# A change to a kernel

A Trainium2 kernel in Tile for eight cores. Each change is traced through the code before it is run; then its result is given, and at the end why.

## The inputs

From the reference program:

~~~python
kernel_name = 'mk_sandwich_d1_jaxref_r8_2f93e9'
_drawn_inputs = setup_float32
def setup_float32(seed: int=0):
    np.random.seed(seed)
    _w = jnp.asarray
    def _L0_attn_setup():
        import math
        import jax, jax.numpy as jnp
        import numpy as np
        N_HEAD = 16
        key = jax.random.key(0)
        k1, k2, k3, k4 = jax.random.split(key, 4)
        B, T, C, R = (4, 256, 128, 64)
        std = 0.02
        return {'hidden_states': jax.random.normal(k1, (B, T, C), dtype=jnp.float32), 'W_basis': jax.random.normal(k2, (R, C), dtype=jnp.float32) * std, 'W_v': jax.random.normal(k3, (C, C), dtype=jnp.float32) * std, 'b_v': jnp.zeros((C,), dtype=jnp.float32), 'W_o': jax.random.normal(k4, (C, C), dtype=jnp.float32) * std, 'b_o': jnp.zeros((C,), dtype=jnp.float32)}
    _L0_attn_in = _L0_attn_setup()
    def _L0_ffn_setup():
        import jax, jax.numpy as jnp
        import numpy as np
        D_IN, D_HID = (128, 512)
        def _ternary(key, shape):
            return jax.random.randint(key, shape, -1, 2).astype(jnp.float32)
        def _tlin(x, w, s):
            return jnp.einsum('bsi,oi->bso', x, w) * s
        key = jax.random.key(0)
        ks = jax.random.split(key, 12)
        inv = lambda fan: 1.0 / np.sqrt(fan).astype(np.float32)
        return {'x': jax.random.normal(ks[0], (4, 256, D_IN), dtype=jnp.float32), 'w1_w': _ternary(ks[1], (D_HID, D_IN)), 'w1_s': jax.random.uniform(ks[2], (D_HID,), dtype=jnp.float32) * inv(D_IN), 'w2_w': _ternary(ks[3], (D_HID, D_IN)), 'w2_s': jax.random.uniform(ks[4], (D_HID,), dtype=jnp.float32) * inv(D_IN), 'h1_w': _ternary(ks[5], (D_HID, D_HID)), 'h1_s': jax.random.uniform(ks[6], (D_HID,), dtype=jnp.float32) * inv(D_HID), 'h2_w': _ternary(ks[7], (D_HID, D_HID)), 'h2_s': jax.random.uniform(ks[8], (D_HID,), dtype=jnp.float32) * inv(D_HID), 'w3_w': _ternary(ks[9], (D_IN, D_HID)), 'w3_s': jax.random.uniform(ks[10], (D_IN,), dtype=jnp.float32) * inv(D_HID)}
    _L0_ffn_in = _L0_ffn_setup()
    _d = {'L0_attn_hidden_states': _L0_attn_in['hidden_states'], 'L0_attn_W_basis': _L0_attn_in['W_basis'], 'L0_attn_W_v': _L0_attn_in['W_v'], 'L0_attn_b_v': _L0_attn_in['b_v'], 'L0_attn_W_o': _L0_attn_in['W_o'], 'L0_attn_b_o': _L0_attn_in['b_o'], 'L0_ffn_w1_w': _L0_ffn_in['w1_w'], 'L0_ffn_w1_s': _L0_ffn_in['w1_s'], 'L0_ffn_w2_w': _L0_ffn_in['w2_w'], 'L0_ffn_w2_s': _L0_ffn_in['w2_s'], 'L0_ffn_h1_w': _L0_ffn_in['h1_w'], 'L0_ffn_h1_s': _L0_ffn_in['h1_s'], 'L0_ffn_h2_w': _L0_ffn_in['h2_w'], 'L0_ffn_h2_s': _L0_ffn_in['h2_s'], 'L0_ffn_w3_w': _L0_ffn_in['w3_w'], 'L0_ffn_w3_s': _L0_ffn_in['w3_s']}
    _x0 = _d['L0_attn_hidden_states']
    _d['L0_attn_hidden_states'] = jax.random.normal(jax.random.fold_in(jax.random.key(0), 1), (8, 1024, 128), dtype=_x0.dtype)
    del _x0
    return _d
def setup_float32(seed=0):
    import zlib
    import numpy as np
    out = dict(_drawn_inputs(seed))
    spreads = {'L0_attn_b_v': (0.0, 0.1), 'L0_attn_b_o': (0.0, 0.1)}
    factors = {}
    for name, (base, spread) in spreads.items():
        noise = np.random.default_rng([zlib.crc32(name.encode()), seed]).standard_normal(out[name].shape)
        drawn = base * np.exp(spread * noise) if base else spread * noise
        out[name] = jnp.asarray(drawn.astype(out[name].dtype))
    for name, factor in factors.items():
        out[name] = (out[name] * factor).astype(out[name].dtype)
    return out
def setup_inputs():
    return {k: jnp.asarray(v).astype(jnp.bfloat16) for k, v in setup_float32(0).items()}
~~~

## The kernel

This version passes the check below.

~~~python
import math
from contextlib import ExitStack
import concourse.bass as bass
import concourse.tile as tile
from concourse import mybir
from concourse.libnrt import PhysicalAddress, get_dma_mask_from_physical, logical_to_physical_core_id
BF = mybir.dt.bfloat16
F32 = mybir.dt.float32
I32 = mybir.dt.int32
ACT = mybir.ActivationFunctionType
ALU = mybir.AluOpType
AX = mybir.AxisListType
ENG = mybir.EngineType
EPS = 1e-5
NEG = -1e30
SAFE_SUM = 1e7
PIECES = [(0, 4), (4, 6), (6, 7), (7, 8)]
def input_shard_spec():
    rank = ("core_a", "core_b", "hbm")
    spec = {"L0_attn_hidden_states": (rank, None, None)}
    for nm in ("h1", "h2"):
        spec[f"L0_ffn_{nm}_w"] = (rank[1:], rank[0])
        spec[f"L0_ffn_{nm}_s"] = (rank[1:],)
    for nm in ("w1", "w2"):
        spec[f"L0_ffn_{nm}_w"] = (rank[1:], None)
        spec[f"L0_ffn_{nm}_s"] = (rank[1:],)
    return spec
def kernel(tc, ins, outs):
    nc = tc.nc
    x = ins["L0_attn_hidden_states"]
    out = outs[0]
    w = {k[3:]: v for k, v in ins.items()}
    with ExitStack() as es:
        const = es.enter_context(tc.tile_pool(name="const", bufs=1))
        work = es.enter_context(tc.tile_pool(name="work", bufs=4))
        small = es.enter_context(tc.tile_pool(name="small", bufs=8))
        psp = es.enter_context(tc.tile_pool(name="psp", bufs=8, space=bass.MemoryType.PSUM))
        dram = es.enter_context(tc.tile_pool(name="dram", bufs=1, space=bass.MemoryType.DRAM))
        es.enter_context(tc.manual_schedule(engines={ENG.PE, ENG.Activation, ENG.DVE, ENG.Pool, ENG.SP}))
        def bank(nm, shape, dt=F32):
            return psp.tile(shape, dt, name=nm, tag="ps")
        x_sb = const.tile([128, 8, 128], BF, name="x_sb")
        xv = x[0].rearrange("(t p) c -> p t c", p=128)
        wb = const.tile([64, 128], BF, name="wb")
        wo = const.tile([128, 128], BF, name="wo")
        wv = const.tile([128, 128], BF, name="wv")
        hn = const.tile([128, 2, 256], BF, name="hn")
        wn = const.tile([128, 2, 128], BF, name="wn")
        w3n = const.tile([128, 512], BF, name="w3n")
        scl = const.tile([128, 4], BF, name="scl")
        vec = {}
        def load_vec(nm, eng=nc.sync):
            vb = const.tile([128, 1], BF, name="vb_" + nm)
            eng.dma_start(out=vb[:], in_=w[nm][:].rearrange("(p t) -> p t", t=1))
            vec[nm] = vb
        nc.sync.dma_start(out=x_sb[:, 0:2, :], in_=xv[:, 0:2, :])
        nc.scalar.dma_start(out=wv[:], in_=w["attn_W_v"][:, :])
        nc.sync.dma_start(out=x_sb[:, 2:4, :], in_=xv[:, 2:4, :])
        nc.scalar.dma_start(out=wo[:], in_=w["attn_W_o"][:, :])
        nc.scalar.preload_act_table_set("natural_log_exp_and_others")
        load_vec("attn_b_v", nc.scalar)
        load_vec("attn_b_o", nc.scalar)
        nc.sync.dma_start(out=wb[:], in_=w["attn_W_basis"][:, :])
        nc.sync.dma_start(out=x_sb[:, 4:8, :], in_=xv[:, 4:8, :])
        for i, nm in enumerate(("ffn_h1", "ffn_h2", "ffn_w1", "ffn_w2")):
            nc.sync.dma_start(out=scl[:, i:i + 1], in_=w[nm + "_s"][:].rearrange("(p t) -> p t", t=1))
        for i, nm in enumerate(("ffn_h1", "ffn_h2", "ffn_w1", "ffn_w2")):
            nc.sync.dma_start(out=hn[:, i, :] if i < 2 else wn[:, i - 2, :], in_=w[nm + "_w"][:, :])
        load_vec("ffn_w3_s")
        nc.sync.dma_start(out=w3n[:], in_=w["ffn_w3_w"][:, :])
        mine = const.tile([128, 640], BF, name="mine")
        wall = const.tile([128, 8, 640], BF, name="wall")
        half = nc.scalar.partition_id() // 4
        recvs = [dram.tile([8, (b - a) * 128, 128], BF, name=f"recv{a}") for a, b in PIECES]
        cc = es.enter_context(tc.collective(replica_groups=[list(range(8))], shared_outs=[wall[:]] + [r[:] for r in recvs], sems=1 + len(PIECES)))
        warm = const.tile([128, 512], BF, name="warm")
        nc.vector.memset(warm[:], 0.0)
        ones = const.tile([128, 128], BF, name="ones")
        nc.vector.memset(ones[:], 1.0)
        neg = const.tile([128, 128], BF, name="neg")
        nc.vector.memset(neg[:], -1.0 / 128)
        epst = const.tile([128, 1], F32, name="epst")
        nc.vector.memset(epst[:], EPS)
        mhalf = const.tile([128, 2], F32, name="mhalf")
        nc.vector.memset(mhalf[:], -0.5)
        onef = const.tile([128, 1], F32, name="onef")
        nc.vector.memset(onef[:], 1.0)
        ident = const.tile([128, 128], BF, name="ident")
        nc.gpsimd.affine_select(out=ident[:], in_=ones[:], pattern=[[-1, 128]], compare_op=ALU.is_equal,
                                fill=0.0, base=0, channel_multiplier=1)
        cent = const.tile([128, 128], BF, name="cent")
        nc.gpsimd.affine_select(out=cent[:], in_=neg[:], pattern=[[-1, 128]], compare_op=ALU.not_equal,
                                fill=1.0 - 1.0 / 128, base=0, channel_multiplier=1)
        va = const.tile([128, 8, 130], BF, name="va")
        nc.gpsimd.memset(va[:, :, 128:129], 1.0)
        wps = bank("warmps", [128, 512])
        def keep_warm(n, cols=512):
            for _ in range(n):
                nc.tensor.matmul(wps[:, 0:cols], lhsT=warm[:, 0:128], rhs=warm[:, 0:cols], start=True, stop=True)
        keep_warm(5)
        xT = const.tile([128, 1024], BF, name="xT")
        LT = const.tile([64, 1024], BF, name="LT")
        mv0 = const.tile([128, 8, 2], F32, name="mv0")
        rs0 = const.tile([128, 8], F32, name="rs0")
        lvw = const.tile([128, 192], BF, name="lvw")
        dg = const.tile([128, 8, 128], BF, name="dg")
        def x_stats(t0, t1):
            sts = []
            for t in range(t0, t1):
                st = small.tile([128, 6], F32, name="st0")
                nc.vector.bn_stats(out=st[:], in_=x_sb[:, t, :])
                sts.append(st)
            for t in range(t0, t1):
                nc.vector.bn_aggr(out=mv0[:, t, :], in_=sts[t - t0][:])
        def x_rstd(c):
            d = rs0[:, c * 4:c * 4 + 4]
            nc.scalar.activation(out=d, in_=mv0[:, c * 4:c * 4 + 4, 1], func=ACT.Ln, bias=epst[:])
            nc.scalar.activation(out=d, in_=d, func=ACT.Exp, scale=-0.5)
        def x_diag(c):
            for t in range(c * 4, c * 4 + 4):
                nc.vector.tensor_scalar(out=dg[:, t, :], in0=ident[:], scalar1=rs0[:, t:t + 1], scalar2=None, op0=ALU.mult)
        def x_cols(t0, t1):
            ps = bank("xps", [128, 512])
            n = (t1 - t0) * 128
            for u, t in enumerate(range(t0, t1)):
                nc.tensor.matmul(ps[:, u * 128:(u + 1) * 128], lhsT=x_sb[:, t, :], rhs=dg[:, t, :], start=True, stop=True)
            nc.scalar.copy(xT[:, t0 * 128:t1 * 128], ps[:, 0:n])
        def latent(t0, t1):
            ps = bank("lps", [64, 512])
            n = (t1 - t0) * 128
            nc.tensor.matmul(ps[:, 0:n], lhsT=lvw[:, 0:64], rhs=xT[:, t0 * 128:t1 * 128], start=True, stop=True)
            nc.scalar.copy(LT[:, t0 * 128:t1 * 128], ps[:, 0:n])
        vps = [None, None]
        def values_mm(c):
            vps[c] = bank("vps", [128, 4, 128])
            for u in range(4):
                t = c * 4 + u
                nc.tensor.matmul(vps[c][:, u, :], lhsT=xT[:, t * 128:(t + 1) * 128], rhs=lvw[:, 64:192], start=True, stop=True)
        x_stats(0, 4)
        junk = const.tile([128, 128], BF, name="junk")
        nm = const.tile([128, 1], F32, name="negm")
        nc.scalar.activation(out=junk[:], in_=wv[:], func=ACT.Copy, scale=-1.0 / 128, accum_out=nm[:])
        wvc = const.tile([128, 128], BF, name="wvc")
        nc.scalar.activation(out=wvc[:], in_=wv[:], func=ACT.Identity, bias=nm[:])
        x_rstd(0)
        aps = bank("aps", [128, 512])
        wbps = bank("wbps", [128, 512])
        woT = const.tile([128, 128], BF, name="woT")
        wbT = const.tile([128, 64], BF, name="wbT")
        nc.tensor.matmul(wbps[:, 0:64], lhsT=wb[:], rhs=ident[0:64, 0:64], start=True, stop=True)
        nc.tensor.matmul(aps[:, 0:128], lhsT=wo[:], rhs=cent[:], start=True, stop=True)
        nc.vector.tensor_copy(wbT[:], wbps[:, 0:64])
        nc.scalar.copy(woT[:], aps[:, 0:128])
        nc.tensor.matmul(wbps[:, 64:128], lhsT=cent[:], rhs=wbT[:], start=True, stop=True)
        nc.vector.tensor_copy(lvw[:, 0:64], wbps[:, 64:128])
        x_diag(0)
        nc.tensor.matmul(aps[:, 128:256], lhsT=wvc[:], rhs=woT[:], start=True, stop=True)
        nc.scalar.copy(lvw[:, 64:192], aps[:, 128:256])
        keep_warm(1, 128)
        bias = const.tile([128, 128], F32, name="bias")
        def bias_row():
            nc.tensor.matmul(aps[:, 256:384], lhsT=vec["attn_b_v"][:].to_broadcast([128, 128]), rhs=woT[:], start=True, stop=False)
            nc.tensor.matmul(aps[:, 256:384], lhsT=vec["attn_b_o"][:].to_broadcast([128, 128]), rhs=cent[:], start=False, stop=True)
            nc.vector.tensor_copy(bias[:], aps[:, 256:384])
        def values(c):
            q = slice(c * 4, c * 4 + 4)
            nc.vector.tensor_tensor(out=va[:, q, 0:128], in0=vps[c][:], in1=bias[:].unsqueeze(1).to_broadcast([128, 4, 128]), op=ALU.add)
        dsc = const.tile([128, 4, 128], BF, name="dsc")
        dw3 = const.tile([128, 128], BF, name="dw3")
        w3T = const.tile([128, 4, 128], BF, name="w3T")
        act, dve = nc.scalar.copy, nc.vector.tensor_copy
        def scale_diag():
            nc.gpsimd.tensor_tensor(out=dsc[:], in0=ident[:].unsqueeze(1).to_broadcast([128, 4, 128]),
                                    in1=scl[:].unsqueeze(2).to_broadcast([128, 4, 128]), op=ALU.mult)
        def share_weights():
            ps = bank("wt", [128, 512])
            for i in range(2):
                for k in range(2):
                    nc.tensor.matmul(ps[:, (i * 2 + k) * 128:(i * 2 + k + 1) * 128], lhsT=hn[:, i, k * 128:(k + 1) * 128], rhs=dsc[:, i, :],
                                     start=True, stop=True)
            pw = bank("wtw", [128, 256])
            for i in range(2):
                nc.tensor.matmul(pw[:, i * 128:(i + 1) * 128], lhsT=wn[:, i, :], rhs=dsc[:, 2 + i, :], start=True, stop=True)
            nc.scalar.copy(mine[:, 0:512], ps[:])
            nc.scalar.copy(mine[:, 512:640], pw[:, bass.ds(half * 128, 128)])
            cc.remote_dma_broadcast_einops(wall[:], mine[:], remote_sem=cc.sems[0], repeat="R p f -> S p R f")
            cc.wait_inc(cc.sems[0], 16, acquire=[wall[:]])
        def hcols(layer, k, o):
            a = layer * 256 + (k % 2) * 128
            return wall[:, (k // 2) * 4 + o, a:a + 128]
        H1, H2 = 0, 1
        def prep_w3(e):
            ps = bank("w3p", [128, 4, 128])
            for i in range(4):
                nc.tensor.matmul(ps[:, i, :], lhsT=w3n[:, i * 128:(i + 1) * 128], rhs=dw3[:], start=True, stop=True)
            e(w3T[:], ps[:])
        pT = const.tile([128, 36 * 128], BF, name="pT")
        GROUPS = [[(0, 0, 1), (1, 0, 2)], [(2, 0, 3)], [(3, 0, 4)], [(4, 0, 4)], [(5, 0, 4)], [(4, 4, 5), (5, 4, 6)],
                  [(6, 0, 4)], [(7, 0, 4)], [(6, 4, 7)], [(7, 4, 8)]]
        pos = {}
        for grp in GROUPS:
            for j, i0, i1 in grp:
                for i in range(i0, i1):
                    pos[j, i] = len(pos) * 128
        def pblk(j, i, n=1):
            return pT[:, pos[j, i]:pos[j, i] + n * 128]
        xr = const.tile([128, 8, 128], BF, name="xr")
        xc = const.tile([128, 8, 128], BF, name="xc")
        xrc = const.tile([128, 8, 128], BF, name="xrc")
        xh = const.tile([128, 8, 128], BF, name="xh")
        xT2 = const.tile([128, 1024], BF, name="xT2")
        sall = const.tile([128, 8], F32, name="sall")
        hh = [const.tile([128, 4, 512], BF, name=f"hh{c}") for c in range(2)]
        ys = [None] * 4
        def lcol(t0, t1):
            return LT[:, t0 * 128:t1 * 128]
        def scores(gi):
            sk = bank("sk", [128, 512])
            n = 0
            for j, i0, i1 in GROUPS[gi]:
                for i in range(i0, i1):
                    nc.tensor.matmul(sk[:, n:n + 128], lhsT=lcol(i, i + 1), rhs=lcol(j, j + 1), start=True, stop=True)
                    n += 128
            j, i0, _ = GROUPS[gi][0]
            nc.scalar.activation(out=pblk(j, i0, n // 128), in_=sk[:, 0:n], func=ACT.Exp, scale=0.125)
        def masks(gi):
            for j, i0, i1 in GROUPS[gi]:
                if i1 == j + 1:
                    nc.gpsimd.affine_select(out=pblk(j, j), in_=pblk(j, j), pattern=[[1, 128]], compare_op=ALU.is_ge, fill=0.0, base=0,
                                            channel_multiplier=-1)
        def safe_scores(j, mq, mk):
            m2 = small.tile([128, 2], F32, name="m2")
            nb = (j + 4) // 4
            for b in range(nb):
                i0, i1 = b * 4, min(j + 1, b * 4 + 4)
                sq = bank("sq", [128, 512])
                n = (i1 - i0) * 128
                nc.tensor.matmul(sq[:, 0:n], lhsT=lcol(j, j + 1), rhs=lcol(i0, i1), start=True, stop=i1 <= j)
                if i1 == j + 1:
                    nc.tensor.matmul(sq[:, n - 128:n], lhsT=ident[:], rhs=mq[:], start=False, stop=True)
                nc.vector.tensor_reduce(out=m2[:, b:b + 1], in_=sq[:, 0:n], axis=AX.X, op=ALU.max, negate=True)
            if nb == 2:
                nc.vector.tensor_tensor(out=m2[:, 0:1], in0=m2[:, 0:1], in1=m2[:, 1:2], op=ALU.min)
            dm = work.tile([128, 128], BF, name="dm")
            nc.vector.tensor_scalar(out=dm[:], in0=ident[:], scalar1=m2[:, 0:1], scalar2=None, op0=ALU.mult)
            for b in range(nb):
                i0, i1 = b * 4, min(j + 1, b * 4 + 4)
                sk = bank("sks", [128, 512])
                n = (i1 - i0) * 128
                for i in range(i0, i1):
                    sl = sk[:, (i - i0) * 128:(i - i0 + 1) * 128]
                    nc.tensor.matmul(sl, lhsT=lcol(i, i + 1), rhs=lcol(j, j + 1), start=True, stop=False)
                    nc.tensor.matmul(sl, lhsT=ones[:], rhs=dm[:], start=False, stop=i != j)
                    if i == j:
                        nc.tensor.matmul(sl, lhsT=ident[:], rhs=mk[:], start=False, stop=True)
                nc.scalar.activation(out=pblk(j, i0, i1 - i0), in_=sk[:, 0:n], func=ACT.Exp, scale=0.125)
        def attend(pr):
            if ys[pr] is None:
                ys[pr] = bank("y", [128, 2, 129])
            for u in range(2):
                j = pr * 2 + u
                for i in range(j + 1):
                    nc.tensor.matmul(ys[pr][:, u, :], lhsT=pblk(j, i), rhs=va[:, i, 0:129], start=i == 0, stop=i == j)
        def sums(pr):
            nc.vector.tensor_copy(sall[:, pr * 2:pr * 2 + 2], ys[pr][:, :, 128])
        rsl = [None] * 4
        def pool_rstd(dst, var, eng=None):
            if eng:
                ve = small.tile([128, 2], F32, name="ve")[:, 0:var.shape[-1]]
                eng.tensor_scalar(out=ve, in0=var, scalar1=EPS, scalar2=None, op0=ALU.add)
                var = ve
            nc.gpsimd.tensor_tensor(out=dst, in0=var, in1=mhalf[:, 0:var.shape[-1]], op=ALU.pow)
        def mean_square(dst, src):
            sq = work.tile([128, 128], BF, name="sq")
            nc.scalar.activation(out=sq[:], in_=src, func=ACT.Square, scale=1.0 / math.sqrt(128.0), accum_out=dst)
        def norm1(pr):
            mv = small.tile([128, 2, 2], F32, name="mv1")
            s = sall[:, pr * 2:pr * 2 + 2]
            s2 = small.tile([128, 2], F32, name="s2")
            sts = []
            for u in range(2):
                st = small.tile([128, 6], F32, name="st1")
                nc.vector.bn_stats(out=st[:], in_=ys[pr][:, u, 0:128])
                sts.append(st)
            nc.vector.scalar_tensor_tensor(out=s2[:], in0=s, scalar=EPS, in1=s, op0=ALU.mult, op1=ALU.mult)
            for u in range(2):
                nc.vector.bn_aggr(out=mv[:, u, :], in_=sts[u][:])
            nc.vector.tensor_tensor(out=s2[:], in0=s2[:], in1=mv[:, :, 1], op=ALU.add)
            rsl[pr] = small.tile([128, 2], F32, name="rs1")
            pool_rstd(rsl[pr][:], s2[:])
        def norm2(pr, by_act):
            var = small.tile([128, 2, 2], F32, name="mv2")
            for u in range(2):
                t = pr * 2 + u
                nc.vector.scalar_tensor_tensor(out=xrc[:, t, :], in0=ys[pr][:, u, 0:128], scalar=rsl[pr][:, u:u + 1], in1=xc[:, t, :],
                                               op0=ALU.mult, op1=ALU.add)
                if by_act:
                    mean_square(var[:, u, 1:2], xrc[:, t, :])
            if not by_act:
                sts = []
                for u in range(2):
                    st = small.tile([128, 6], F32, name="st2")
                    nc.vector.bn_stats(out=st[:], in_=xrc[:, pr * 2 + u, :])
                    sts.append(st)
                for u in range(2):
                    nc.vector.bn_aggr(out=var[:, u, :], in_=sts[u][:])
            rsl[pr] = small.tile([128, 2], F32, name="rs2")
            pool_rstd(rsl[pr][:], var[:, :, 1], nc.gpsimd if by_act else nc.vector)
        def normed_rows(pr, eng):
            for u in range(2):
                t = pr * 2 + u
                if eng == "dve":
                    nc.vector.tensor_scalar(out=xh[:, t, :], in0=xrc[:, t, :], scalar1=rsl[pr][:, u:u + 1], scalar2=None, op0=ALU.mult)
                else:
                    nc.gpsimd.tensor_tensor(out=xh[:, t, :], in0=xrc[:, t, :], in1=rsl[pr][:, u:u + 1].to_broadcast([128, 128]), op=ALU.mult)
        def normed_cols(pr, eng):
            tp = bank("tp", [128, 256], BF)
            for u in range(2):
                nc.tensor.transpose(tp[:, u * 128:(u + 1) * 128], xh[:, pr * 2 + u, :], ident[:])
            eng(xT2[:, pr * 256:(pr + 1) * 256], tp[:])
        def mu_of(c):
            return mv0[:, c * 4:c * 4 + 4, 0].unsqueeze(2).to_broadcast([128, 4, 128])
        def residual_rows(c):
            q = slice(c * 4, c * 4 + 4)
            nc.gpsimd.tensor_tensor(out=xr[:, q, :], in0=xrc[:, q, :], in1=mu_of(c), op=ALU.add)
        def centred_rows(c):
            q = slice(c * 4, c * 4 + 4)
            nc.gpsimd.tensor_tensor(out=xc[:, q, :], in0=x_sb[:, q, :], in1=mu_of(c), op=ALU.subtract)
        def glu(c):
            cols = slice(c * 512, (c + 1) * 512)
            for o in range(4):
                p1 = bank("p1", [128, 512])
                nc.tensor.matmul(p1[:], lhsT=wall[:, o, 512:640], rhs=xT2[:, cols], start=True, stop=True)
                g = work.tile([128, 512], BF, name="g")
                nc.scalar.activation(out=g[:], in_=p1[:], func=ACT.Silu)
                p2 = bank("p2", [128, 512])
                nc.tensor.matmul(p2[:], lhsT=wall[:, 4 + o, 512:640], rhs=xT2[:, cols], start=True, stop=True)
                nc.vector.tensor_tensor(out=hh[c][:, o, :], in0=p2[:], in1=g[:], op=ALU.mult)
        x_cols(0, 2)
        x_cols(2, 4)
        latent(0, 2)
        latent(2, 4)
        x_stats(4, 8)
        bias_row()
        scores(0)
        x_rstd(1)
        masks(0)
        values_mm(0)
        values(0)
        x_diag(1)
        scores(1)
        scores(2)
        x_cols(4, 8)
        latent(4, 8)
        centred_rows(0)
        masks(1)
        masks(2)
        scale_diag()
        values_mm(1)
        attend(0)
        sums(0)
        norm1(0)
        share_weights()
        scores(3)
        attend(1)
        sums(1)
        norm1(1)
        values(1)
        scores(4)
        scores(5)
        masks(5)
        scores(6)
        norm2(0, False)
        scores(7)
        scores(8)
        masks(8)
        scores(9)
        masks(9)
        norm2(1, False)
        nc.scalar.preload_act_table_set("silu_and_others")
        centred_rows(1)
        attend(2)
        normed_rows(0, "dve")
        sums(2)
        normed_cols(0, dve)
        attend(3)
        normed_rows(1, "dve")
        sums(3)
        normed_cols(1, dve)
        residual_rows(0)
        nc.gpsimd.tensor_tensor(out=dw3[:], in0=cent[:], in1=vec["ffn_w3_s"][:].to_broadcast([128, 128]), op=ALU.mult)
        norm1(2)
        norm1(3)
        o_sb = const.tile([128, 8, 128], BF, name="o_sb")
        a1 = [const.tile([128, 4, 512], BF, name=f"a1{c}") for c in range(2)]
        a2 = [const.tile([128, 4, 512], BF, name=f"a2{c}") for c in range(2)]
        def hidden_mm(src, wT, o, c0, n):
            p = bank("p", [128, 512])
            for k in range(4):
                nc.tensor.matmul(p[:, 0:n], lhsT=hcols(wT, k, o), rhs=src[:, k, c0:c0 + n], start=k == 0, stop=k == 3)
            return p
        def hidden_act(p, dst, o, c0, n):
            nc.scalar.activation(out=dst[:, o, c0:c0 + n], in_=p[:, 0:n], func=ACT.Gelu)
        def hidden(src, wT, dst, c0, n):
            for o in range(4):
                hidden_act(hidden_mm(src, wT, o, c0, n), dst, o, c0, n)
        xr2 = const.tile([128, 6, 128], BF, name="xr2")
        def regroup(t0, t1):
            rows = dram.tile([(t1 - t0) * 128, 128], BF, name=f"rows{t0}")
            nc.sync.dma_start(out=rows[:, :].rearrange("(t p) c -> p t c", p=128), in_=xr[:, t0:t1, :])
            nc.sync.dma_start(out=xr2[:, t0:t1, :], in_=rows[:, :].rearrange("(p u) c -> p u c", p=128))
        def project(t0, t1, piece):
            z = bank("z", [128, 2, 128])
            p0, p1 = piece
            n = p1 - p0
            c = p0 // 4
            a = (p0 % 4) * 128
            for i, t in enumerate(range(t0, t1)):
                for k in range(4):
                    nc.tensor.matmul(z[:, i, :], lhsT=a2[c][:, k, a:a + n * 128][:, t - p0::n], rhs=w3T[:, k, :], start=k == 0, stop=k == 3)
            return z, t0, t1, small.tile([128, 2], F32, name="rs3")
        def stats3(*zs):
            for z, t0, t1, rs in zs:
                n = t1 - t0
                mv = small.tile([128, 2, 2], F32, name="mv3")
                sts = []
                for i in range(n):
                    st = small.tile([128, 6], F32, name="st3")
                    nc.vector.bn_stats(out=st[:], in_=z[:, i, :])
                    sts.append(st)
                for i in range(n):
                    nc.vector.bn_aggr(out=mv[:, i, :], in_=sts[i][:])
                pool_rstd(rs[:, 0:n], mv[:, 0:n, 1], nc.vector)
        def rows3(zr):
            z, t0, t1, rs = zr
            for i, t in enumerate(range(t0, t1)):
                nc.vector.scalar_tensor_tensor(out=o_sb[:, t, :], in0=z[:, i, :], scalar=rs[:, i:i + 1], in1=(xr2 if t < 6 else xr)[:, t, :], op0=ALU.mult, op1=ALU.add)
        def masks_to_root():
            tot = 0
            root = logical_to_physical_core_id(0, 0)
            for r in range(1, 8):
                tot += bin(get_dma_mask_from_physical(logical_to_physical_core_id(r, 0), root)).count("1")
            return tot
        arrivals = masks_to_root()
        def send(pi):
            t0, t1 = PIECES[pi]
            recv = recvs[pi]
            ptc = lambda a: a.rearrange("(p u) c -> p u c", p=128)
            for arm in tc.SwitchCoreId([ENG.Pool, ENG.SP], n=128):
                rank = arm.logical % 8
                if rank:
                    phys = logical_to_physical_core_id(arm.logical - rank, 0)
                    pa = PhysicalAddress.from_phys(phys)
                    cc.remote_dma(ptc(recv[rank]), o_sb[:, t0:t1, :], remote_sem=cc.sems[1 + pi], pid=pa.pnc, routing_id=pa.rid,
                                  dma_engine_mask=get_dma_mask_from_physical(arm.pa.phys, phys))
                else:
                    nc.sync.dma_start(out=ptc(out[0][t0 * 128:t1 * 128, :]), in_=o_sb[:, t0:t1, :])
                    if pi == 0:
                        cc.wait_entry_barrier(synchronizes=[r[:] for r in recvs])
                    cc.wait_inc(cc.sems[1 + pi], arrivals, acquire=[recv[:]])
                    blocks = lambda a: a.rearrange("r (b q) c -> r b (q c)", q=16)
                    nc.sync.dma_start(out=blocks(out[1:8, t0 * 128:t1 * 128, :]), in_=blocks(recv[1:8, :, :]))
        cps = bank("cps", [1, 8])
        ok = const.tile([1, 8], F32, name="ok")
        okm = const.tile([1, 1], I32, name="okm")
        def check_sums():
            nc.tensor.matmul(cps[:], lhsT=onef[:], rhs=sall[:], start=True, stop=True)
            nc.vector.tensor_scalar(out=ok[:], in0=cps[:], scalar1=SAFE_SUM, scalar2=None, op0=ALU.is_le)
            nc.vector.tensor_reduce(out=okm[:], in_=ok[:], axis=AX.X, op=ALU.min)
        check_sums()
        glu(0)
        norm2(2, True)
        norm2(3, True)
        normed_rows(2, "dve")
        normed_rows(3, "dve")
        prep_w3(act)
        hidden(hh[0], H1, a1[0], 0, 512)
        normed_cols(2, dve)
        normed_cols(3, dve)
        glu(1)
        residual_rows(1)
        hidden(a1[0], H2, a2[0], 0, 512)
        flag = nc.values_load(okm[0:1, 0:1], engines=[ENG.PE, ENG.Activation, ENG.DVE, ENG.Pool, ENG.SP], min_val=0, max_val=1)
        with tc.If(flag == 0):
            mq = const.tile([128, 128], BF, name="mq")
            nc.gpsimd.memset(mq[:], 0.0)
            mk = const.tile([128, 128], BF, name="mk")
            nc.gpsimd.affine_select(out=mk[:], in_=mq[:], pattern=[[1, 128]], compare_op=ALU.is_ge,
                                    fill=NEG, base=0, channel_multiplier=-1)
            nc.gpsimd.affine_select(out=mq[:], in_=mq[:], pattern=[[-1, 128]], compare_op=ALU.is_ge,
                                    fill=NEG, base=0, channel_multiplier=1)
            nc.scalar.preload_act_table_set("natural_log_exp_and_others")
            for pr in range(4):
                for u in range(2):
                    safe_scores(pr * 2 + u, mq, mk)
                ys[pr] = None
                attend(pr)
                sums(pr)
                norm1(pr)
                norm2(pr, False)
                normed_rows(pr, "dve")
                normed_cols(pr, dve)
            for c in range(2):
                residual_rows(c)
                glu(c)
            hidden(hh[0], H1, a1[0], 0, 512)
            hidden(a1[0], H2, a2[0], 0, 512)
            nc.scalar.preload_act_table_set("gelu_and_others")
        regroup(0, 4)
        regroup(4, 6)
        hidden(hh[1], H1, a1[1], 0, 256)
        zs = project(0, 2, (0, 4)), project(2, 4, (0, 4))
        stats3(*zs)
        hidden(a1[1], H2, a2[1], 0, 256)
        rows3(zs[0])
        rows3(zs[1])
        send(0)
        hidden(hh[1], H1, a1[1], 256, 256)
        z4 = project(4, 6, (4, 6))
        stats3(z4)
        hidden(a1[1], H2, a2[1], 256, 128)
        rows3(z4)
        send(1)
        hidden(a1[1], H2, a2[1], 384, 128)
        z6 = project(6, 7, (6, 7))
        stats3(z6)
        z7 = project(7, 8, (7, 8))
        stats3(z7)
        rows3(z6)
        send(2)
        rows3(z7)
        send(3)
~~~

## The check

Each version is built for the chip and then run in the instruction-level simulator with its race detector on. The run must end, and the outputs must be finite and agree with the reference within bounds. A version can fail by a data race, a semaphore race, a deadlock, NaN or inf, wrong values, a read of memory that it has not written, or a refusal by the build. The simulator fills memory that was never written with NaN and refuses most reads of bytes that still belong to an earlier tile. Tile gives a tile its slot at its first write; tiles of one tag take their slots in the order in which the code first writes them, while other ready work may be reordered; a deadlock over slots is found when the kernel is built.

## Change 1, to the kernel above

~~~diff
--- before.py
+++ after.py
@@ -13,7 +13,7 @@
 ENG = mybir.EngineType
 EPS = 1e-5
 NEG = -1e30
-SAFE_SUM = 1e7
+BASIS_SAFE = 4.0
 PIECES = [(0, 4), (4, 6), (6, 7), (7, 8)]
 def input_shard_spec():
     rank = ("core_a", "core_b", "hbm")
@@ -49,19 +49,19 @@
         w3n = const.tile([128, 512], BF, name="w3n")
         scl = const.tile([128, 4], BF, name="scl")
         vec = {}
-        def load_vec(nm, eng=nc.sync):
+        def load_vec(nm):
             vb = const.tile([128, 1], BF, name="vb_" + nm)
-            eng.dma_start(out=vb[:], in_=w[nm][:].rearrange("(p t) -> p t", t=1))
+            nc.sync.dma_start(out=vb[:], in_=w[nm][:].rearrange("(p t) -> p t", t=1))
             vec[nm] = vb
+        nc.scalar.preload_act_table_set("natural_log_exp_and_others")
         nc.sync.dma_start(out=x_sb[:, 0:2, :], in_=xv[:, 0:2, :])
-        nc.scalar.dma_start(out=wv[:], in_=w["attn_W_v"][:, :])
         nc.sync.dma_start(out=x_sb[:, 2:4, :], in_=xv[:, 2:4, :])
-        nc.scalar.dma_start(out=wo[:], in_=w["attn_W_o"][:, :])
-        nc.scalar.preload_act_table_set("natural_log_exp_and_others")
-        load_vec("attn_b_v", nc.scalar)
-        load_vec("attn_b_o", nc.scalar)
         nc.sync.dma_start(out=wb[:], in_=w["attn_W_basis"][:, :])
+        nc.sync.dma_start(out=wv[:], in_=w["attn_W_v"][:, :])
+        nc.sync.dma_start(out=wo[:], in_=w["attn_W_o"][:, :])
         nc.sync.dma_start(out=x_sb[:, 4:8, :], in_=xv[:, 4:8, :])
+        load_vec("attn_b_v")
+        load_vec("attn_b_o")
         for i, nm in enumerate(("ffn_h1", "ffn_h2", "ffn_w1", "ffn_w2")):
             nc.sync.dma_start(out=scl[:, i:i + 1], in_=w[nm + "_s"][:].rearrange("(p t) -> p t", t=1))
         for i, nm in enumerate(("ffn_h1", "ffn_h2", "ffn_w1", "ffn_w2")):
@@ -97,7 +97,7 @@
         def keep_warm(n, cols=512):
             for _ in range(n):
                 nc.tensor.matmul(wps[:, 0:cols], lhsT=warm[:, 0:128], rhs=warm[:, 0:cols], start=True, stop=True)
-        keep_warm(5)
+        keep_warm(6)
         xT = const.tile([128, 1024], BF, name="xT")
         LT = const.tile([64, 1024], BF, name="LT")
         mv0 = const.tile([128, 8, 2], F32, name="mv0")
@@ -112,12 +112,12 @@
                 sts.append(st)
             for t in range(t0, t1):
                 nc.vector.bn_aggr(out=mv0[:, t, :], in_=sts[t - t0][:])
-        def x_rstd(c):
-            d = rs0[:, c * 4:c * 4 + 4]
-            nc.scalar.activation(out=d, in_=mv0[:, c * 4:c * 4 + 4, 1], func=ACT.Ln, bias=epst[:])
+        def x_rstd(t0, t1):
+            d = rs0[:, t0:t1]
+            nc.scalar.activation(out=d, in_=mv0[:, t0:t1, 1], func=ACT.Ln, bias=epst[:])
             nc.scalar.activation(out=d, in_=d, func=ACT.Exp, scale=-0.5)
-        def x_diag(c):
-            for t in range(c * 4, c * 4 + 4):
+        def x_diag(t0, t1):
+            for t in range(t0, t1):
                 nc.vector.tensor_scalar(out=dg[:, t, :], in0=ident[:], scalar1=rs0[:, t:t + 1], scalar2=None, op0=ALU.mult)
         def x_cols(t0, t1):
             ps = bank("xps", [128, 512])
@@ -136,27 +136,37 @@
             for u in range(4):
                 t = c * 4 + u
                 nc.tensor.matmul(vps[c][:, u, :], lhsT=xT[:, t * 128:(t + 1) * 128], rhs=lvw[:, 64:192], start=True, stop=True)
-        x_stats(0, 4)
-        junk = const.tile([128, 128], BF, name="junk")
-        nm = const.tile([128, 1], F32, name="negm")
-        nc.scalar.activation(out=junk[:], in_=wv[:], func=ACT.Copy, scale=-1.0 / 128, accum_out=nm[:])
-        wvc = const.tile([128, 128], BF, name="wvc")
-        nc.scalar.activation(out=wvc[:], in_=wv[:], func=ACT.Identity, bias=nm[:])
-        x_rstd(0)
         aps = bank("aps", [128, 512])
         wbps = bank("wbps", [128, 512])
         woT = const.tile([128, 128], BF, name="woT")
         wbT = const.tile([128, 64], BF, name="wbT")
+        junk = const.tile([128, 128], BF, name="junk")
+        nm = const.tile([128, 1], F32, name="negm")
+        wvc = const.tile([128, 128], BF, name="wvc")
+        gram = const.tile([64, 1], F32, name="gram")
+        okm = const.tile([1, 1], I32, name="okm")
+        x_stats(0, 2)
+        x_rstd(0, 2)
         nc.tensor.matmul(wbps[:, 0:64], lhsT=wb[:], rhs=ident[0:64, 0:64], start=True, stop=True)
+        x_stats(2, 4)
+        nc.scalar.activation(out=junk[:], in_=wv[:], func=ACT.Copy, scale=-1.0 / 128, accum_out=nm[:])
+        nc.vector.tensor_copy(wbT[:], wbps[:, 0:64])
+        x_rstd(2, 4)
+        x_diag(0, 2)
+        keep_warm(1, 256)
+        nc.tensor.matmul(wbps[:, 64:128], lhsT=cent[:], rhs=wbT[:], start=True, stop=True)
+        x_cols(0, 2)
+        nc.vector.tensor_copy(lvw[:, 0:64], wbps[:, 64:128])
+        x_diag(2, 4)
+        nc.scalar.activation(out=wvc[:], in_=wv[:], func=ACT.Identity, bias=nm[:])
         nc.tensor.matmul(aps[:, 0:128], lhsT=wo[:], rhs=cent[:], start=True, stop=True)
-        nc.vector.tensor_copy(wbT[:], wbps[:, 0:64])
+        latent(0, 2)
+        x_cols(2, 4)
+        nc.tensor.matmul(wbps[0:64, 128:192], lhsT=lvw[:, 0:64], rhs=lvw[:, 0:64], start=True, stop=True)
         nc.scalar.copy(woT[:], aps[:, 0:128])
-        nc.tensor.matmul(wbps[:, 64:128], lhsT=cent[:], rhs=wbT[:], start=True, stop=True)
-        nc.vector.tensor_copy(lvw[:, 0:64], wbps[:, 64:128])
-        x_diag(0)
+        latent(2, 4)
         nc.tensor.matmul(aps[:, 128:256], lhsT=wvc[:], rhs=woT[:], start=True, stop=True)
         nc.scalar.copy(lvw[:, 64:192], aps[:, 128:256])
-        keep_warm(1, 128)
         bias = const.tile([128, 128], F32, name="bias")
         def bias_row():
             nc.tensor.matmul(aps[:, 256:384], lhsT=vec["attn_b_v"][:].to_broadcast([128, 128]), rhs=woT[:], start=True, stop=False)
@@ -263,7 +273,8 @@
                     nc.tensor.matmul(ys[pr][:, u, :], lhsT=pblk(j, i), rhs=va[:, i, 0:129], start=i == 0, stop=i == j)
         def sums(pr):
             nc.vector.tensor_copy(sall[:, pr * 2:pr * 2 + 2], ys[pr][:, :, 128])
-        rsl = [None] * 4
+        rsl = [const.tile([128, 2], F32, name=f"rs1{p}") for p in range(4)]
+        rsm = [const.tile([128, 2], F32, name=f"rs2{p}") for p in range(4)]
         def pool_rstd(dst, var, eng=None):
             if eng:
                 ve = small.tile([128, 2], F32, name="ve")[:, 0:var.shape[-1]]
@@ -286,7 +297,6 @@
             for u in range(2):
                 nc.vector.bn_aggr(out=mv[:, u, :], in_=sts[u][:])
             nc.vector.tensor_tensor(out=s2[:], in0=s2[:], in1=mv[:, :, 1], op=ALU.add)
-            rsl[pr] = small.tile([128, 2], F32, name="rs1")
             pool_rstd(rsl[pr][:], s2[:])
         def norm2(pr, by_act):
             var = small.tile([128, 2, 2], F32, name="mv2")
@@ -304,15 +314,14 @@
                     sts.append(st)
                 for u in range(2):
                     nc.vector.bn_aggr(out=var[:, u, :], in_=sts[u][:])
-            rsl[pr] = small.tile([128, 2], F32, name="rs2")
-            pool_rstd(rsl[pr][:], var[:, :, 1], nc.gpsimd if by_act else nc.vector)
+            pool_rstd(rsm[pr][:], var[:, :, 1], nc.gpsimd if by_act else nc.vector)
         def normed_rows(pr, eng):
             for u in range(2):
                 t = pr * 2 + u
                 if eng == "dve":
-                    nc.vector.tensor_scalar(out=xh[:, t, :], in0=xrc[:, t, :], scalar1=rsl[pr][:, u:u + 1], scalar2=None, op0=ALU.mult)
+                    nc.vector.tensor_scalar(out=xh[:, t, :], in0=xrc[:, t, :], scalar1=rsm[pr][:, u:u + 1], scalar2=None, op0=ALU.mult)
                 else:
-                    nc.gpsimd.tensor_tensor(out=xh[:, t, :], in0=xrc[:, t, :], in1=rsl[pr][:, u:u + 1].to_broadcast([128, 128]), op=ALU.mult)
+                    nc.gpsimd.tensor_tensor(out=xh[:, t, :], in0=xrc[:, t, :], in1=rsm[pr][:, u:u + 1].to_broadcast([128, 128]), op=ALU.mult)
         def normed_cols(pr, eng):
             tp = bank("tp", [128, 256], BF)
             for u in range(2):
@@ -336,61 +345,81 @@
                 p2 = bank("p2", [128, 512])
                 nc.tensor.matmul(p2[:], lhsT=wall[:, 4 + o, 512:640], rhs=xT2[:, cols], start=True, stop=True)
                 nc.vector.tensor_tensor(out=hh[c][:, o, :], in0=p2[:], in1=g[:], op=ALU.mult)
-        x_cols(0, 2)
-        x_cols(2, 4)
-        latent(0, 2)
-        latent(2, 4)
+        def check_basis():
+            nc.scalar.activation(out=junk[0:64, 0:64], in_=wbps[0:64, 128:192], func=ACT.Square, accum_out=gram[:])
+            nc.tensor.matmul(wbps[0:1, 192:193], lhsT=gram[:], rhs=onef[0:64, :], start=True, stop=True)
+            nc.vector.tensor_scalar(out=okm[:], in0=wbps[0:1, 192:193], scalar1=BASIS_SAFE, scalar2=None, op0=ALU.is_le)
+        scores(0)
+        masks(0)
         x_stats(4, 8)
         bias_row()
-        scores(0)
-        x_rstd(1)
-        masks(0)
         values_mm(0)
+        x_rstd(4, 8)
         values(0)
-        x_diag(1)
+        x_diag(4, 8)
         scores(1)
+        masks(1)
         scores(2)
+        masks(2)
         x_cols(4, 8)
+        centred_rows(0)
+        keep_warm(1, 256)
+        check_basis()
         latent(4, 8)
-        centred_rows(0)
-        masks(1)
-        masks(2)
-        scale_diag()
-        values_mm(1)
         attend(0)
         sums(0)
         norm1(0)
-        share_weights()
-        scores(3)
+        scale_diag()
         attend(1)
         sums(1)
         norm1(1)
-        values(1)
+        values_mm(1)
+        scores(3)
+        share_weights()
+        norm2(0, False)
         scores(4)
         scores(5)
         masks(5)
+        values(1)
         scores(6)
-        norm2(0, False)
+        flag = nc.values_load(okm[0:1, 0:1], engines=[ENG.PE, ENG.Activation, ENG.DVE, ENG.Pool, ENG.SP], min_val=0, max_val=1)
         scores(7)
+        norm2(1, False)
         scores(8)
         masks(8)
         scores(9)
         masks(9)
-        norm2(1, False)
-        nc.scalar.preload_act_table_set("silu_and_others")
-        centred_rows(1)
         attend(2)
         normed_rows(0, "dve")
+        attend(3)
+        with tc.If(flag == 0):
+            mq = const.tile([128, 128], BF, name="mq")
+            nc.gpsimd.memset(mq[:], 0.0)
+            mk = const.tile([128, 128], BF, name="mk")
+            nc.gpsimd.affine_select(out=mk[:], in_=mq[:], pattern=[[1, 128]], compare_op=ALU.is_ge,
+                                    fill=NEG, base=0, channel_multiplier=-1)
+            nc.gpsimd.affine_select(out=mq[:], in_=mq[:], pattern=[[-1, 128]], compare_op=ALU.is_ge,
+                                    fill=NEG, base=0, channel_multiplier=1)
+            for pr in range(4):
+                for u in range(2):
+                    safe_scores(pr * 2 + u, mq, mk)
+                attend(pr)
+            for pr in range(2):
+                sums(pr)
+                norm1(pr)
+                norm2(pr, False)
+            normed_rows(0, "dve")
+        nc.scalar.preload_act_table_set("silu_and_others")
+        normed_cols(0, dve)
+        normed_rows(1, "dve")
+        normed_cols(1, dve)
         sums(2)
-        normed_cols(0, dve)
-        attend(3)
-        normed_rows(1, "dve")
         sums(3)
-        normed_cols(1, dve)
-        residual_rows(0)
+        centred_rows(1)
         nc.gpsimd.tensor_tensor(out=dw3[:], in0=cent[:], in1=vec["ffn_w3_s"][:].to_broadcast([128, 128]), op=ALU.mult)
         norm1(2)
         norm1(3)
+        residual_rows(0)
         o_sb = const.tile([128, 8, 128], BF, name="o_sb")
         a1 = [const.tile([128, 4, 512], BF, name=f"a1{c}") for c in range(2)]
         a2 = [const.tile([128, 4, 512], BF, name=f"a2{c}") for c in range(2)]
@@ -460,14 +489,7 @@
                     cc.wait_inc(cc.sems[1 + pi], arrivals, acquire=[recv[:]])
                     blocks = lambda a: a.rearrange("r (b q) c -> r b (q c)", q=16)
                     nc.sync.dma_start(out=blocks(out[1:8, t0 * 128:t1 * 128, :]), in_=blocks(recv[1:8, :, :]))
-        cps = bank("cps", [1, 8])
-        ok = const.tile([1, 8], F32, name="ok")
-        okm = const.tile([1, 1], I32, name="okm")
-        def check_sums():
-            nc.tensor.matmul(cps[:], lhsT=onef[:], rhs=sall[:], start=True, stop=True)
-            nc.vector.tensor_scalar(out=ok[:], in0=cps[:], scalar1=SAFE_SUM, scalar2=None, op0=ALU.is_le)
-            nc.vector.tensor_reduce(out=okm[:], in_=ok[:], axis=AX.X, op=ALU.min)
-        check_sums()
+        regroup(0, 4)
         glu(0)
         norm2(2, True)
         norm2(3, True)
@@ -480,33 +502,6 @@
         glu(1)
         residual_rows(1)
         hidden(a1[0], H2, a2[0], 0, 512)
-        flag = nc.values_load(okm[0:1, 0:1], engines=[ENG.PE, ENG.Activation, ENG.DVE, ENG.Pool, ENG.SP], min_val=0, max_val=1)
-        with tc.If(flag == 0):
-            mq = const.tile([128, 128], BF, name="mq")
-            nc.gpsimd.memset(mq[:], 0.0)
-            mk = const.tile([128, 128], BF, name="mk")
-            nc.gpsimd.affine_select(out=mk[:], in_=mq[:], pattern=[[1, 128]], compare_op=ALU.is_ge,
-                                    fill=NEG, base=0, channel_multiplier=-1)
-            nc.gpsimd.affine_select(out=mq[:], in_=mq[:], pattern=[[-1, 128]], compare_op=ALU.is_ge,
-                                    fill=NEG, base=0, channel_multiplier=1)
-            nc.scalar.preload_act_table_set("natural_log_exp_and_others")
-            for pr in range(4):
-                for u in range(2):
-                    safe_scores(pr * 2 + u, mq, mk)
-                ys[pr] = None
-                attend(pr)
-                sums(pr)
-                norm1(pr)
-                norm2(pr, False)
-                normed_rows(pr, "dve")
-                normed_cols(pr, dve)
-            for c in range(2):
-                residual_rows(c)
-                glu(c)
-            hidden(hh[0], H1, a1[0], 0, 512)
-            hidden(a1[0], H2, a2[0], 0, 512)
-            nc.scalar.preload_act_table_set("gelu_and_others")
-        regroup(0, 4)
         regroup(4, 6)
         hidden(hh[1], H1, a1[1], 0, 256)
         zs = project(0, 2, (0, 4)), project(2, 4, (0, 4))
~~~

### Trace

**1. Hunks, in order.**
- `SAFE_SUM` becomes `BASIS_SAFE = 4.0`.
- All early loads go to `nc.sync`; the Ln/Exp table preload moves first.
- `keep_warm(6)` on `wps`.
- `x_rstd` and `x_diag` take tile ranges.
- The prologue is interleaved. New tiles are `gram` [64,1] and an early `okm`; new matmuls write `wbps` columns 128:192 and 192:193.
- `rsl` and `rsm` become const tiles, replacing the `small` tiles `rs1`, `rs2`.
- `check_basis` replaces `check_sums`, and `cps`, `ok` go.
- The main sequence is reordered. `values_load` and the `If` move before the GLU, and the `If` body shrinks without `ys[pr] = None`.
- `regroup(0, 4)` moves before `glu(0)`.

**2. Names.** Is anything used before definition? `okm` and `gram` are made before `check_basis` and `values_load`. `onef`, `ident`, `cent` and `epst` are made before the prologue. `regroup` is called after its `def`, and `rows{t0}` is still a separate tile for each call. `SAFE_SUM`, `cps` and `ok` have no remaining reader. `x_rstd` and `x_diag` have only two-argument calls: (0,2), (2,4), (4,8). Names hold.

**3. Prologue data.** `x_stats(0, 2)` fills `mv0` 0:2, `x_rstd(0, 2)` makes `rs0` 0:2, and `x_diag(0, 2)` makes `dg` 0:2 before `x_cols(0, 2)`. The same chain covers 2:4 before `x_cols(2, 4)`. Does `latent(0, 2)` read `lvw[:, 0:64]` early? `nc.vector.tensor_copy(lvw[:, 0:64], wbps[:, 64:128])` stands after `x_cols(0, 2)` and before `latent`, so Tile sees the write first. `lvw[:, 64:192]` is written by `nc.scalar.copy` from `aps` before `values_mm(0)`. `woT` precedes its use in `aps[:, 128:256]`, and `wvc` has `nm` from the accumulating copy two ACT operations earlier. Every read is preceded in trace order by its writer.

**4. New matmuls.** `lhsT=lvw[:, 0:64]`, `rhs=lvw[:, 0:64]`: K=128, M=64, N=64, output [64,64] at `wbps[0:64, 128:192]`, matching. `lhsT=gram[:]` [64,1] and `onef[0:64, :]` [64,1], both fp32, give [1,1] at column 192. Does `start=True` harm anything in that bank? The Trainium skill's PSUM page says the first flag clears bits, not data, over the bank and touched quadrants; every `wbps` group is one matmul, so no open sum is lost. Engine collisions inside the bank: ACT reads 128:192 and makes `gram`, which the second matmul reads, so PE is ordered after ACT; the DVE compare reads what PE wrote. The earlier DVE read of 64:128 produces the `lvw` that the Gram matmul reads. Each neighbour is tied by data.

**5. Operand legality.** `activation(out=junk[0:64, 0:64], in_=wbps[0:64, 128:192], func=ACT.Square, accum_out=gram[:])`: PSUM in, SBUF out, 64 partitions throughout. `junk` was last touched by an ACT write, the same engine, and nothing reads it. The compare has one PSUM input, an immediate, and an int32 [1,1] output in SBUF; VectorE converts 1.0 to 1. GpSimd gets no PSUM operand. These are allowed.

**6. Which way does the flag go?** W_basis entries have std 0.02. Gram diagonals are near 128·0.0004 = 0.051; squared over 64 gives about 0.17. The 4032 off-diagonals have variance about 2.05e-5 each, adding about 0.083. The total is about 0.25, below 4.0, so `okm` = 1 and the `If` is skipped. Is the unguarded path safe? Latent norms squared are about 3.3, times 0.125 is below one, so the exponentials are small.

**7. PSUM slots, eight of tag `ps`.** Long-lived tiles: `wps` to the second `keep_warm(1, 256)`, `wbps` to `check_basis`, `aps` to `bias_row`, `vps[0]` to `values(0)`. At `latent(2, 4)`: `wps`, `wbps`, `aps`, plus xps/lps tiles that ACT empties at once; under eight. At `x_cols(4, 8)`: `wps`, `wbps`, sk tiles already exponentiated, one xps. At `share_weights`: y0, y1, `vps[1]`, sk, wt, wtw make six. `vps[1]` is freed by `values(1)`.

**8. Does keeping `ys` through the `If` jam the slots?** `attend(pr)` inside now rewrites the same four tiles, so y0 to y3 are all held. Four slots remain; `safe_scores` needs one sq or sks at a time, each with an immediate reader. After the block y0 and y1 have no later access. y2 and y3 stay until `norm2(2, True)` and `norm2(3, True)`, leaving six for tp, p1, p2. `glu(0)` frees p1 by Silu and p2 by the DVE multiply, neither needing y2 or y3 to go. No slot cycle appears.

**9. State across the `If`.** With the block inside, pairs 0 and 1 redo sums, norm1, norm2; `normed_rows(0)` is redone, and `normed_rows(1)`, both `normed_cols`, and `sums(2)`, `sums(3)` come afterward. So stale copies do not survive even if taken. The `rsl`/`rsm` split: `norm1` writes `rsl`, `norm2` reads `rsl` and writes `rsm`, and `normed_rows` reads `rsm`; each pair is written before being read.

**10. Attention order.** `scores(0)` reads LT 0:256. `scores(1)` and `scores(2)` need columns to 512, written by `latent(2, 4)`. `scores(3)` comes after `latent(4, 8)`. `masks` follows for groups 0, 1, 2, 5, 8, 9, exactly those ending on a diagonal. `attend(0)`, `attend(1)` need `va` 0:4 (`values(0)`); `attend(2)`, `attend(3)` need 4:8 (`values(1)`), already issued. The ones column is set by the early memset. `centred_rows(0)` precedes `norm2(0)`, and `centred_rows(1)` precedes `norm2(2)`.

**11. Late part.** `regroup(0, 4)` reads `xr` 0:4 after `residual_rows(0)`, which follows norm2 of pairs 0 and 1; nothing rewrites those rows now that the fallback is earlier. `regroup(4, 6)` follows `residual_rows(1)`. The row-buffer write and read-back go through one DRAM tile that Tile tracks, needed because the DMA page says the same queue does not order them.

**12. Cross-core waits.** Does the weight exchange depend on anything behind its own wait? `mine` needs `dsc`, from `scale_diag()`, placed before `share_weights`, and the loaded weights. Every core sends before its `wait_inc` on `cc.sems[0]`. Later Pool work such as `norm2(0)` may queue behind that wait but feeds no send of weights. Which engine performs the wait is not printed; neither choice closes a cycle. Piece semaphores and `arrivals` are unchanged.

**13. Tables.** The skipped block no longer needs a restoring preload: Exp runs before it, and `silu_and_others` is loaded after it. The ScalarE page says a load is placed before any activation that needs one, covering Gelu and Square.

**14. Weighing.** No fault was found. The riskiest access is the reuse of `wbps` by three engines with `okm` feeding the branch; it closes on `gram` linking ACT to PE and the compare reading PE's output. Residual doubt lies in builder rules for the four y tiles shared with the `If` and the register kept from `values_load`. The forecast is that the version should pass.

Verdict before the run: it passes the check (chance of passing: 85 in 100).

### Result

The version passed the check.

## Why change 1 passed

A near version read memory that it had not written, or went out of bounds:

~~~text
concourse.bass_interp.WorkerFailure: Worker process crashed during simulation: 3 (exit code 1), 4 (exit code 1), 6 (exit code 1), 7 (exit code 1)
Worker 3 raised RuntimeError: Attempt to read data for sbuf tensor rs2_754 (id: 118) accessed memory that's uninitialized
(The other workers' errors are in this exception's `raised`, and on stderr.)
~~~

From that version to this one:

~~~diff
--- before.py
+++ after.py
@@ -274,5 +274,6 @@
         def sums(pr):
             nc.vector.tensor_copy(sall[:, pr * 2:pr * 2 + 2], ys[pr][:, :, 128])
-        rsl = [None] * 4
+        rsl = [const.tile([128, 2], F32, name=f"rs1{p}") for p in range(4)]
+        rsm = [const.tile([128, 2], F32, name=f"rs2{p}") for p in range(4)]
         def pool_rstd(dst, var, eng=None):
             if eng:
@@ -297,5 +298,4 @@
                 nc.vector.bn_aggr(out=mv[:, u, :], in_=sts[u][:])
             nc.vector.tensor_tensor(out=s2[:], in0=s2[:], in1=mv[:, :, 1], op=ALU.add)
-            rsl[pr] = small.tile([128, 2], F32, name="rs1")
             pool_rstd(rsl[pr][:], s2[:])
         def norm2(pr, by_act):
@@ -315,13 +315,12 @@
                 for u in range(2):
                     nc.vector.bn_aggr(out=var[:, u, :], in_=sts[u][:])
-            rsl[pr] = small.tile([128, 2], F32, name="rs2")
-            pool_rstd(rsl[pr][:], var[:, :, 1], nc.gpsimd if by_act else nc.vector)
+            pool_rstd(rsm[pr][:], var[:, :, 1], nc.gpsimd if by_act else nc.vector)
         def normed_rows(pr, eng):
             for u in range(2):
                 t = pr * 2 + u
                 if eng == "dve":
-                    nc.vector.tensor_scalar(out=xh[:, t, :], in0=xrc[:, t, :], scalar1=rsl[pr][:, u:u + 1], scalar2=None, op0=ALU.mult)
+                    nc.vector.tensor_scalar(out=xh[:, t, :], in0=xrc[:, t, :], scalar1=rsm[pr][:, u:u + 1], scalar2=None, op0=ALU.mult)
                 else:
-                    nc.gpsimd.tensor_tensor(out=xh[:, t, :], in0=xrc[:, t, :], in1=rsl[pr][:, u:u + 1].to_broadcast([128, 128]), op=ALU.mult)
+                    nc.gpsimd.tensor_tensor(out=xh[:, t, :], in0=xrc[:, t, :], in1=rsm[pr][:, u:u + 1].to_broadcast([128, 128]), op=ALU.mult)
         def normed_cols(pr, eng):
             tp = bank("tp", [128, 256], BF)
~~~

The easiest place to break was the reciprocal-deviation tile that is live across `with tc.If(flag == 0):`. The test inputs leave the flag at 1, so the arm is skipped.

In the near version `norm2` rebound the Python list with `rsl[pr] = small.tile([128, 2], F32, name="rs2")`. The arm's calls to `norm1(pr)` and `norm2(pr, False)` for pairs 0 and 1 ran at trace time and left `rsl[pr]` naming tiles that only the arm writes. `normed_rows(1, "dve")` stands after the arm, so it read an `rs2` tile that the skipped arm never filled. The message names `rs2_754` as uninitialized; by the code this is pair 1's tile, since `normed_rows(1, "dve")` is the only read after the arm of an `rs2` tile that the arm made: pair 0's rows are made before the arm and again inside it.

Here `rsm = [const.tile([128, 2], F32, name=f"rs2{p}") for p in range(4)]` gives one fixed tile per pair. `norm2(1, False)` before the branch and the one inside both write it through `pool_rstd(rsm[pr][:], ...)`, so the later read finds data on either path. The same holds for `ys`, since `ys[pr] = None` was removed. The rule, that a tile read after a branch must be written on the path taken, comes from the code and the message.

On a chip. No chip run of this version is shown, and a pass in the simulator leaves that open.

The trace in hindsight. The forecast was right, but the deciding point got one sentence. Step 9 named the `rsl`/`rsm` split and closed it on write order, "each pair is written before being read", without asking what a skipped arm leaves in the Python list. Step 14 ranked `wbps` as riskiest; the near run failed at `rs2`.

Step 7's counts stand: `vps[0]` is read by `values(0)` before `x_cols(4, 8)`, and at `share_weights` `wps` has had its last use, so six is right. Step 3 miscounts in "two ACT operations earlier": the Ln and Exp of `x_rstd(2, 4)` and the copy in `x_cols(0, 2)` stand between the accumulating copy and the write of `wvc`, so it is four earlier; the order still holds. Step 12 is wrong to let an engine perform the wait and Pool work queue behind it: `cc.wait_inc` here only declares the count and holds no engine, and later reads and writes of `wall` wait for it; its conclusion that no cycle closes stands.

The result settles step 14's doubt about the held y tiles and the early `values_load`; the arm's values are not run.

To carry over. When a conditional block calls helpers that rebind a Python list entry to a new tile, check every later use of that entry on the path that skips the block: the tile must be written there too.
